# A change to a kernel

A Trainium2 kernel in raw Bass. Each change is traced through the code before it is run; then its result is given, and at the end why.

## The inputs

The reference program's inputs, by name, type and shape:

~~~text
L0_attn_x: float32 [2, 2048, 128]
L0_attn_Wq: float32 [128, 128]
L0_attn_Wk: float32 [128, 128]
L0_attn_Wv: float32 [128, 128]
L0_attn_Wo: float32 [128, 128]
L0_attn_Wf: float32 [16, 128]
L0_attn_delta: float32 [16]
L0_attn_norm_weight: float32 [128]
L0_ffn_Wr: float32 [8, 128]
L0_ffn_W1: float32 [8, 512, 128]
L0_ffn_W2: float32 [8, 128, 512]
L0_ffn_W3: float32 [8, 512, 128]
~~~

## The kernel

This version passes the check below. Parts that the changes do not touch are left out, as marked.

~~~python
from contextlib import ExitStack
import numpy as np
import concourse.bass as bass
from concourse import mybir
F32 = mybir.dt.float32
F16 = mybir.dt.float16
BF16 = mybir.dt.bfloat16
I32 = mybir.dt.int32
ALU = mybir.AluOpType
ACT = mybir.ActivationFunctionType
AX_X = mybir.AxisListType.X
P = 128
BATCH, SEQ, D = 2, 2048, 128
TOK = BATCH * SEQ
NCH = TOK // P
CPB = NCH // BATCH
H, HD = 16, 8
SUB = 64
NS = P // SUB
E, FF = 8, 512
FB = FF // P
R = E - 1
GRP = 4
NGRP = NCH // GRP
NBLK = NCH + R - 1
ROW = D + 1
LN_EPS, RMS_EPS = 1e-5, 1e-6
WS = 64.0
QS = 2.0 * WS
OS = QS * QS * WS
BIG = -1.0e30
DROWS = 3 * H + 3 * NS + SUB
NLB, NSEL = 3 * H, 3 * NS
COLS = {}
# ... lines 35 to 40 left out
NCONST = _at
NKEPT = COLS["smask"][1]
# ... lines 43 to 47 left out
    def put(name, v):
        a, b = COLS[name]
        c[:, a:b] = v
# ... lines 51 to 76 left out
    def bits(a):
        return (np.ascontiguousarray(a).view(np.uint32) >> 16).astype(np.uint16)
    return bits(left), bits(right.reshape(DROWS, H * SUB))
def build(nc, x, wqkv, wo, wrf, delta, nw, w13, w2, const, dleft, dright, out,
          qk_scr, lb_scr, xsort, ytok):
    dleft, dright = dleft.bitcast(BF16), dright.bitcast(BF16)
    with ExitStack() as ctx:
        def sb(name, shape, dt=F32):
            return ctx.enter_context(nc.sbuf_tensor(name, shape, dt))
        def sem(name):
            return ctx.enter_context(nc.semaphore(name))
        def wait(eng, s, value):
            if isinstance(value, int) and value <= 0:
                return
            eng.wait_ge(s, value)
        def at(eng, value):
            return value if isinstance(value, int) else eng.snap(value)
        def loop(eng, count, body, peel=1, start=0):
            for i in range(start, start + peel):
                body(i)
            if start + peel < count:
                with eng.Fori(start + peel, count) as i:
                    body(i)
        class Region:
            def __init__(self, name, kib):
                self.tensor, self.at, self.size = sb(name, [P, kib * 256]), 0, kib * 256
            def take(self, shape, dt=F32):
                per = 1 if dt in (F32, I32) else 2
                n = int(np.prod(shape[1:]))
                words = -(-n // per)
                a = self.at
                self.at += words
                assert self.at <= self.size, (self.at, self.size)
                v = self.tensor[0:shape[0], a:a + words]
                if dt != F32:
                    v = v.bitcast(dt)
                names = "abcd"[:len(shape) - 1]
                if len(shape) > 2:
                    v = v.rearrange(f"p ({' '.join(names)}) -> p {' '.join(names)}",
                                    **{k: m for k, m in zip(names[1:], shape[2:])})
                return v
            def again(self, at=0):
                self.at = at
        PS = ctx.enter_context(nc.psum_tensor("PS", [P, 8, 512], F32))
        kept_cst = sb("kept_cst", [P, NKEPT])
        w2_first = sb("w2_first", [P, FB, D])
        x_sb = sb("x_sb", [P, NCH, D])
        rows = sb("rows", [P, NCH, ROW])
        attn = rows[:, :, 0:D]
# ... lines 126 to 129 left out
        sdec = sb("sdec", [P, NCH, H])
        dec = sb("dec", [P, NCH * NS])
        small = sb("small", [P, 12, NCH])
        mean_var = sb("mean_var", [P, 2, GRP, 2])
        stats = sb("stats", [P, 2, GRP, 6])
        g0, g1, ssq, sdv, rstd = (small[:, k, :] for k in range(5))
        rmax, rsum, ptop, den, den2, oscore, slot = (small[:, k, :] for k in range(5, 12))
        slot_i = sb("slot_i", [P, NCH], I32)
        expert = sb("expert", [1, NBLK], I32)
        ids = sb("ids", [P, NBLK], I32)
        eps = sb("eps", [P, 3])
        eps_ln, eps_rms, one = eps[:, 0:1], eps[:, 1:2], eps[:, 2:3]
        wrf_sb = sb("wrf_sb", [P, E + H])
        delta_sb = sb("delta_sb", [P, H])
        nw_sb = sb("nw_sb", [P, 1])
# ... lines 145 to 147 left out
        Z = Region("Z", 48)
# ... lines 149 to 172 left out
        def cc(name):
            a, b = COLS[name]
            return kept_cst[:, a:b] if b <= NKEPT else early_cst[:, a - NKEPT:b - NKEPT]
        C = Region("C", 44)
# ... lines 177 to 197 left out
        o_sb = C.take([P, 2, D])
        squares = C.take([P, 2, D])
# ... lines 200 to 204 left out
        C.again()
        silu = C.take([P, 2, FF])
        hid = C.take([P, 2, FF])
        ysb = C.take([P, 2, D])
        yt = C.take([P, NCH, D])
        C.again(late)
        xrow = C.take([P, 2, ROW])
        xsh = C.take([P, 2, P], F16)
# ... lines 213 to 216 left out
            def __missing__(self, name):
                self[name] = sem(name)
                return self[name]
        S = Sems()
        NCONSTDMA = 4
        lg = PS[:, 2:4, :].rearrange("p b (c n) -> p (b c) n", n=2 * 512 // NCH)
        rank_ps = PS[:, 4, 0:NCH * R].rearrange("p (c e) -> p c e", e=R)
        ntok_ps = PS[:, 4, NCH * R:2 * NCH * R].rearrange("p (c e) -> p e c", e=R)
        def chunk(i, b, k=0):
            return ((b - k) % 2) * CPB + i + (b - k) // 2
        LEAD = 4
        NQ = 8
        def share(q):
            return slice(q * NCH // NQ, (q + 1) * NCH // NQ)
        block = ctx.enter_context(nc.Block())
        @block.sync
        def _(sp):
            def load_x(i):
                for u in range(4):
                    gs = bass.ds(at(sp, (4 * i + u) * GRP), GRP)
                    wait(sp, S[f"x_in{u}"], 16 * i)
                    sp.dma_start(x_sb[:, gs, :], x.rearrange("(c p) d -> p c d", p=P)[:, gs, :]
                                 ).then_inc(S[f"x_in{u}"], 16)
            loop(sp, NGRP // 4, load_x)
            def load_w(i):
                for u in range(4):
                    e = at(sp, 4 * i + u)
                    wait(sp, S["w_lo"], 4 * i + u - 3)
                    sp.dma_start(wstage[:, u, :, :], w13[:, bass.ds(e, 1)].rearrange("p o w f -> p (o w) f")
                                 ).then_inc(S[f"stage_in{u}"], 16)
# ... lines 247 to 255 left out
            def store_parts(g):
                v = g % 4
                sp.wait_ge(S["qk_hi"], 2 * g + 2)
                sp.wait_ge(S["qk_lo"], 2 * g + 2)
                if g == 4:
                    sp.wait_ge(S["qk_out0"], 16)
                    load_stack(0, 0)
                    for b in range(2):
                        load_exponents(chunk(0, b), b)
                sp.dma_start(qk_scr[g * GRP:(g + 1) * GRP].rearrange("c k r i -> r (c k) i"),
                             parts[:, v].rearrange("p c k i -> p (c k) i")).then_inc(S[f"qk_out{v}"], 16)
            def load_stack(cs, b):
                of_chunk = qk_scr[bass.ds(cs, 1)].rearrange("o k r i -> (o k) r i")
                sp.dma_start(qk_st[b][0:2 * HD], of_chunk.rearrange("(t k) (d h) i -> (k d) t (h i)", k=2, h=H)
                             ).then_inc(S[f"st_in{b}"], 16)
                sp.dma_start(qk_st[b][2 * HD:3 * HD], of_chunk[0::3].rearrange("t (d h) i -> d t (h i)", h=H)
                             ).then_inc(S[f"st_in{b}"], 16)
            def load_exponents(cs, b):
                sp.dma_start(dR[NLB:NLB + NSEL, b, :],
                             lb_scr[:, bass.ds(cs, 1)].rearrange("p o s h i -> (p o) s (h i)")
                             ).then_inc(S[f"dr_in{b}"], 16)
            def store_exponents():
                sp.wait_ge(S["lb_parts"], 3)
                for k in range(4):
                    for p in range(3):
                        sp.dma_start(lb_scr[p, 8 * k:8 * k + 8].rearrange("c s h i -> h (c s) i"),
                                     lbS[32 * k:32 * k + H, p, :].rearrange("p (n i) -> p n i", i=SUB)
                                     ).then_inc(S["lb_moved"], 16)
            def load_exponent_rows():
                sp.wait_ge(S["lb_moved"], 16 * 12)
                for p in range(3):
                    sp.dma_start(dL[p * H:(p + 1) * H].rearrange("p c (s i) -> p (c s) i", i=SUB),
                                 lb_scr[p].rearrange("c s h i -> h (c s) i")).then_inc(S["dl_in"], 16)
            for g in range(NGRP):
                store_parts(g)
                if g == 0:
                    store_exponents()
                if g == 1:
                    load_exponent_rows()
            def load_step(i):
                for b in range(2):
                    n, c = 2 * i + b, chunk(i, b)
# ... lines 298 to 310 left out
                        sp.wait_ge(S["qk_f32"], 2 * NGRP)
                    wait(sp, S["pe_i"], used)
                    sp.dma_start(q_now[:, b, :], qT[:, tok]).then_inc(S[f"q_in{b}"], 16)
            loop(sp, CPB, load_step)
            for b in range(2):
                sp.wait_ge(S[f"scattered{b}"], 16 * CPB)
            sp.wait_ge(S["pe_a"], 2 * NCH - 2)
            def load_rows(i):
                for u in range(2):
                    n = 2 * i + u
                    tok = bass.ds(at(sp, n * P), P)
                    wait(sp, S["xs_ps"], n - 1)
                    wait(sp, S["id_copied"], n - 1)
                    sp.dma_start(xrow[:, u, :], xsort[tok, :]).then_inc(S[f"xrow_in{u}"], 16)
            load_rows(0)
            for b in range(2):
                sp.wait_ge(S[f"q_in{b}"], 16 * CPB)
            sp.dma_start(w2_sb[:, 1:E], w2[:, 1:E]).then_inc(S["w2_in"], 16)
            loop(sp, NBLK // 2, load_rows, peel=0, start=1)
            for u in range(2):
                sp.wait_ge(S[f"y_out{u}"], 16 * (NBLK // 2))
            token_rows = [t[0:TOK].rearrange("(c p) d -> p c d", p=P) for t in (ytok, out)]
            for q in range(NQ):
                sp.dma_start(yt[:, share(q)], token_rows[0][:, share(q)]).then_inc(S[f"yt_in{q}"], 16)
            for q in range(NQ):
                sp.wait_ge(S["dve_out"], (q + 1) * NCH // NQ)
                sp.dma_start(token_rows[1][:, share(q)], yt[:, share(q)]).then_inc(S["stored"], 16)
            sp.wait_ge(S["stored"], 16 * NQ)
        @block.gpsimd
        def _(pool):
            pool.memset(zero, 0.0).then_inc(S["pool_init"], 1)
# ... lines 342 to 347 left out
            def low(i):
                for u in range(2):
                    g = 2 * i + u
                    cols = bass.ds(g * GRP * P, GRP * P)
                    pool.wait_ge(S["xnT_sb"], g + 1)
                    pool.wait_ge(S["xh_ready"], g + 1)
                    pool.tensor_tensor(xl[:, cols], xnT[:, u, :], xh[:, cols], ALU.subtract).then_inc(S["xl_ready"], 1)
            loop(pool, NGRP // 2, low)
            pool.dma_start(xsort.rearrange("(p n) r -> p n r", n=NBLK), zero).then_inc(S["init_out"], 16)
            pool.wait_ge(S["lbT_sb"], 1)
            pool.wait_ge(S["tot_ps"], 1)
# ... lines 359 to 361 left out
            def low_parts():
                def group(i):
                    for v in range(4):
                        g = 4 * i + v
                        cols = bass.ds(g * GRP * P, GRP * P)
                        wait(pool, S[f"qk_out{v}"], 16 * i)
                        for t, src in ((0, qT[:, cols]), (1, kT[:, v, :])):
                            pool.wait_ge(S["qk_hi"], 2 * g + 1 + t)
                            pool.tensor_tensor(parts[:, v, :, 1 + t, :], src.rearrange("p (c i) -> p c i", i=P),
                                               parts[:, v, :, 3 * t, :], ALU.subtract).then_inc(S["qk_lo"], 1)
                loop(pool, NGRP // 4, group)
            pool.wait_ge(S["const_in"], 16 * NCONSTDMA)
            pool.wait_ge(S["init_out"], 16)
            pool.wait_ge(S["slots"], 1)
            low_parts()
            pool.wait_ge(S["decays"], 3)
# ... lines 378 to 382 left out
            def scatter(n):
                b, c = n % 2, chunk(n // 2, n % 2)
                wait(pool, S[f"scattered{b}"], 16 * (n // 2))
                pool.indirect_dma_start(xsort, bass.IndirectOffsetOnAxis(ap=slot_i[:, c:c + 1], axis=0),
                                        rows[:, c, :], None).then_inc(S[f"scattered{b}"], 16)
            for n in range(NCH):
                b, c = n % 2, chunk(n // 2, n % 2)
                wait(pool, S["pe_u"], n - 1)
                pool.tensor_tensor(kd[:, b, :].rearrange("p (d h) -> p d h", h=H),
                                   k2[:, c, :].rearrange("p (d h) -> p d h", h=H),
                                   sdec[:, c, :].unsqueeze(1).broadcast_to([P, HD, H]),
                                   ALU.mult).then_inc(S["pool_kd"], 1)
                wait(pool, S["pe_av"], n - 1)
                pool.tensor_tensor(v2[:, b, :].rearrange("p (h s e) -> p h s e", s=NS, e=HD),
                                   v_sb[:, c, :].rearrange("p (h e) -> p h e", e=HD).unsqueeze(2)
                                   .broadcast_to([P, H, NS, HD]),
                                   cc("smask").unsqueeze(1).unsqueeze(3).broadcast_to([P, H, NS, HD]),
                                   ALU.mult).then_inc(S["pool_v2"], 1)
                for k in range(n + LEAD if n else 0, min(n + LEAD + 1, NCH)):
                    scatter(k)
            for n in range(NBLK):
                pool.wait_ge(S["y_sb"], n + 1)
                pool.wait_ge(S["id_copied"], n + 1)
                pool.indirect_dma_start(ytok, bass.IndirectOffsetOnAxis(ap=ids[:, n:n + 1], axis=0),
                                        ysb[:, n % 2, :], None).then_inc(S[f"y_out{n % 2}"], 16)
                c = n - LEAD
                if c == 0:
                    pool.wait_ge(S["rms"], 1)
                if 0 <= c < NCH:
                    pool.tensor_scalar(attn[:, c, :], attn[:, c, :], rstd[:, c:c + 1], None, ALU.mult
                                       ).then_inc(S["pool_attn"], 1)
                    pool.wait_ge(S["pool_attn"], c + 1)
                    pool.tensor_tensor(x_sb[:, c, :], x_sb[:, c, :], attn[:, c, :], ALU.add).then_inc(S["x_done"], 1)
        @block.scalar
        def _(act):
            for dst, src in ((kept_cst[:], const[:, 0:NKEPT]), (wrf_sb[:], wrf), (early_cst, const[:, NKEPT:NCONST]),
                             (delta_sb[:], delta.partition_broadcast(P))):
                act.dma_start(dst, src).then_inc(S["const_in"], 16)
            act.wait_ge(S["eps_set"], 3)
            def deviation(g):
                gs = slice(g * GRP, (g + 1) * GRP)
                act.wait_ge(S["ln_aggr"], g + 1)
                act.activation(sdv[:, gs], mean_var[:, g % 2, :, 1], ACT.Sqrt, bias=eps_ln).then_inc(S["ln_sd"], 1)
            deviation(0)
            for g in range(NGRP):
# ... lines 428 to 432 left out
                wait(act, S["xl_ready"], g - 1)
                act.activation(xnT[:, u, :], PS[:, u, :], ACT.Copy).then_inc(S["xnT_sb"], 1)
                act.activation(xh[:, g * GRP * P:(g + 1) * GRP * P], PS[:, u, :], ACT.Copy).then_inc(S["xh_ready"], 1)
                act.wait_ge(S[f"stage_in{g % 4}"], 16 * (g // 4) + 16)
                act.activation(w13h[:, g, :, 0, :], wstage[:, g % 4, :, :], ACT.Copy, scale=WS).then_inc(S["w_hi"], 1)
            act.wait_ge(S["weights_in"], 16 * 4)
            act.activation(wqh[:], wraw.rearrange("p w d -> p (w d)"), ACT.Copy, scale=WS).then_inc(S["wq_hi"], 1)
            act.wait_ge(S["forget_abs"], 1)
            act.activation(ze, ze, ACT.Exp).then_inc(S["forget_exp"], 1)
# ... lines 442 to 455 left out
            def exponent_part(p):
                act.wait_ge(S["lb_rest"], p)
                act.activation(lbS[:, p, :], lbT, ACT.Copy).then_inc(S["lb_parts"], 1)
# ... lines 459 to 483 left out
            def attend(i):
                for b in range(2):
                    n = 2 * i + b
                    known = isinstance(n, int)
                    def has(k):
                        return not known or 0 <= n - k < NCH
                    def decays(half):
                        act.wait_ge(S["pe_d"], 2 * n + half + 1)
                        wait(act, S["dve_p"], 2 * n + half - 1)
                        act.activation(ebuf[:, half, :], PS[:, 0, :], ACT.Exp).then_inc(S["act_e"], 1)
                    if has(0):
                        decays(0)
                    if has(3):
# ... lines 497 to 499 left out
                        act.activation(attn[:, bass.ds(chunk(i, b, 3), 1), :].rearrange("p o d -> p (o d)"),
                                       PS[:, 6 + u, 256:384], ACT.Copy).then_inc(S["act_attn"], 1)
                    if has(0):
                        decays(1)
                        act.wait_ge(S["g_a"], n + 1)
                        wait(act, S["g_y"], n - 1)
                        act.activation(hid0[:, b, :], PS[:, 2, :], ACT.Tanh, scale=0.5 / WS).then_inc(S["g_tanh"], 1)
                    if has(2):
                        wait(act, S["act_ss"], n - 3)
                        act.wait_ge(S["dve_o"], n - 1)
                        act.activation(squares[:, b, :], o_sb[:, b, :], ACT.Square,
                                       accum_out=ssq[:, bass.ds(chunk(i, b, 2), 1)]).then_inc(S["act_ss"], 1)
                        act.wait_ge(S["pe_t"], n - 1)
                        wait(act, S["pe_w"], n - 3)
                        act.activation(oT[:, b, :], PS[:, 4 + b, 384:512], ACT.Copy).then_inc(S["act_ot"], 1)
            act.wait_ge(S["lb_moved"], 16 * 12)
            act.wait_ge(S["qk_lo"], 2 * NGRP)
            act.wait_ge(S["k2_ready"], NGRP)
            def sorted_hi(n, u):
                act.wait_ge(S["xs_ps"], n + 1)
                wait(act, S["f_b"], n - 1)
                wait(act, S["xs_lo"], n - 1)
                act.activation(xsh[:, u, :], PS[:, u, 0:P], ACT.Copy).then_inc(S["xs_hi"], 1)
            loop(act, CPB, attend, peel=2)
            sorted_hi(0, 0)
            sorted_hi(1, 1)
            attend(CPB)
            act.wait_ge(S["pe_w"], NCH)
            act.wait_ge(S["scattered1"], 16 * CPB)
            act.activation(attn[:, NCH - 1, :], PS[:, 7, 256:384], ACT.Copy).then_inc(S["act_attn"], 1)
            def silu_of(n, u):
                act.wait_ge(S["f_a"], n + 1)
                wait(act, S["f_h"], n - 1)
                act.activation(silu[:, u, :], PS[:, 2 + 4 * u, :], ACT.Silu, scale=1.0 / WS).then_inc(S["f_silu"], 1)
            def y_copy(n, u, turn):
                act.wait_ge(S["f_y"], n + 1)
                wait(act, S[f"y_out{u}"], 16 * turn)
                act.activation(ysb[:, u, :], PS[:, 4 + u, 0:D], ACT.Copy).then_inc(S["y_sb"], 1)
            def routed(i):
                for v in range(2):
                    n, u = 2 * i + 1 + v, (1 + v) % 2
                    sorted_hi(n + 1, 1 - u)
                    silu_of(n, u)
                    y_copy(n - 1, 1 - u, i)
            act.wait_ge(S["dve_p"], 2 * NCH)
            silu_of(0, 0)
            routed(0)
            act.wait_ge(S["act_ss"], NCH)
            act.activation(sdv, ssq, ACT.Sqrt, scale=1.0 / D, bias=eps_rms).then_inc(S["rms_sd"], 1)
            loop(act, NBLK // 2 - 1, routed, start=1)
            silu_of(NBLK - 1, 1)
            y_copy(NBLK - 2, 0, NBLK // 2 - 1)
            y_copy(NBLK - 1, 1, NBLK // 2 - 1)
        @block.vector
        def _(dve):
            count = {}
            def link(ins, name):
                count[name] = count.get(name, 0) + 1
                ins.then_inc(S[name], 1)
                dve.wait_ge(S[name], count[name])
            dve.memset(eps_ln, LN_EPS).then_inc(S["eps_set"], 1)
            dve.memset(eps_rms, RMS_EPS * OS * OS).then_inc(S["eps_set"], 1)
            dve.memset(one, 1.0).then_inc(S["eps_set"], 1)
            dve.memset(lf[:, NCH * H:], 0.0)
            assert NGRP == E
# ... lines 565 to 577 left out
            def low_w(e):
                dve.wait_ge(S["w_hi"], e + 1)
                dve.scalar_tensor_tensor(w13h[:, e, :, 1, :], wstage[:, e % 4, :, :], WS, w13h[:, e, :, 0, :],
                                         ALU.mult, ALU.subtract).then_inc(S["w_lo"], 1)
            statistics(0)
            for g in range(NGRP):
# ... lines 584 to 602 left out
            link(dve.tensor_scalar(zm, zf, 0.0, None, ALU.min), "forget")
            dve.scalar_tensor_tensor(ze, zm, 2.0, zf, ALU.mult, ALU.subtract).then_inc(S["forget_abs"], 1)
            link(dve.tensor_copy(rl, lg[:, :, 0:E]), "router")
            link(dve.tensor_reduce(rmax, rl, AX_X, ALU.max), "router")
# ... lines 607 to 615 left out
            link(dve.scalar_tensor_tensor(den2, rsum, 1e-9, den, ALU.mult, ALU.max), "router")
            link(dve.reciprocal(den, den2), "router")
            dve.scalar_tensor_tensor(g0, rexp[:, :, 0], 0.5 / (WS * WS), den, ALU.mult, ALU.mult).then_inc(S["gates"], 1)
            dve.scalar_tensor_tensor(g1, ptop, 1.0 / WS, den, ALU.mult, ALU.mult).then_inc(S["gates"], 1)
            link(dve.tensor_tensor(eq, eq, cc("order").unsqueeze(1).broadcast_to([P, NCH, R]), ALU.mult), "router")
            link(dve.tensor_reduce(oscore, eq, AX_X, ALU.max), "router")
            dve.tensor_tensor(oh, eq, oscore.unsqueeze(2).broadcast_to([P, NCH, R]), ALU.is_equal).then_inc(S["onehot"], 1)
            dve.wait_ge(S["wq_hi"], 1)
            dve.wait_ge(S["weights_in"], 16 * 4)
            dve.scalar_tensor_tensor(wql[:], wraw.rearrange("p w d -> p (w d)"), WS, wqh[:],
                                     ALU.mult, ALU.subtract).then_inc(S["wq_lo"], 1)
            dve.tensor_scalar(wo_sb[:], wo_raw, nw_sb[:, 0:1], None, ALU.mult).then_inc(S["wo_ready"], 1)
            dve.wait_ge(S["rank_ps"], 1)
            link(dve.tensor_copy(tt, ntok_ps), "router")
# ... lines 630 to 673 left out
            dve.wait_ge(S["decays"], 3)
            dve.wait_ge(S["gates"], 2)
            dve.wait_ge(S["qk_lo"], 2 * NGRP)
            link(dve.memset(state[:, :, 0, :], 0.0), "state_zero")
            def finish(i, b):
                n = 2 * i + b
                u, c = (b - 1) % 2, chunk(i, b, 1)
                dve.wait_ge(S["pe_i"], n)
                dve.wait_ge(S["dve_s1"], n)
                dve.scalar_tensor_tensor(state[:, u, 0, :], state[:, u, 1, :], dec[:, bass.ds(c * NS + 1, 1)],
                                         um[:, u, 1, :], ALU.mult, ALU.add).then_inc(S["dve_s0"], 1)
                dve.wait_ge(S["pe_av"], n)
                wait(dve, S["dve_o"], n - 1)
                dve.tensor_tensor(o1.rearrange("p (h d) -> p h d", d=HD),
                                  PS[:, 4 + u, 256:384].rearrange("p (h d) -> p h d", d=HD),
                                  elb[:, bass.ds(c, 1), :].rearrange("p o h -> p (o h)").unsqueeze(2).broadcast_to([P, H, HD]),
                                  ALU.mult).then_inc(S["dve_o1"], 1)
                dve.wait_ge(S["dve_o1"], n)
                wait(dve, S["pe_t"], n - 2)
                wait(dve, S["act_ss"], n - 2)
                av = PS[0:SUB, 4 + u, 0:2 * D].rearrange("p (h s e) -> p h s e", s=NS, e=HD)
                for s in range(NS):
                    tok = slice(s * SUB, (s + 1) * SUB)
                    last = dve.tensor_tensor(o_sb[tok, u, :].rearrange("p (h e) -> p h e", e=HD),
                                             o1[tok, :].rearrange("p (h e) -> p h e", e=HD),
                                             av[:, :, s, :], ALU.add)
                last.then_inc(S["dve_o"], 1)
                dve.wait_ge(S["g_y"], n)
                cx = bass.ds(n - 1, 1)
                x_rows = x_sb[:, cx, :].rearrange("p o d -> p (o d)")
                dve.scalar_tensor_tensor(x_rows, PS[:, 6 + u, 384:512], g0[:, cx], x_rows,
                                         ALU.mult, ALU.add).then_inc(S["dve_y"], 1)
            def attend(i):
                for b in range(2):
                    n, c = 2 * i + b, chunk(i, b)
                    for half in range(2):
# ... lines 710 to 715 left out
                        dve.tensor_tensor(pbuf[:, b, half * 512:(half + 1) * 512], ebuf[:, half, :], PS[:, 1, :],
                                          ALU.mult).then_inc(S["dve_p"], 1)
                    dve.wait_ge(S["g_tanh"], n + 1)
                    dve.scalar_tensor_tensor(hid0[:, b, :], hid0[:, b, :], 1.0, PS[:, 2, :], ALU.add, ALU.mult
                                             ).then_inc(S["g_silu"], 1)
                    dve.wait_ge(S["g_silu"], n + 1)
                    dve.wait_ge(S["g_b"], n + 1)
                    dve.tensor_tensor(hid0[:, b, :], hid0[:, b, :], PS[:, 3, :], ALU.mult).then_inc(S["g_h"], 1)
                    dve.wait_ge(S["pe_u"], n + 1)
                    wait(dve, S["dve_s0"], n - 1)
                    dve.tensor_tensor(um[:, b].rearrange("p s (h e) -> p s h e", e=HD),
                                      PS[:, 6 + b, 0:2 * D].rearrange("p (h s e) -> p s h e", s=NS, e=HD),
                                      cc("hmask").unsqueeze(1).unsqueeze(3).broadcast_to([P, NS, H, HD]),
                                      ALU.mult).then_inc(S["dve_um"], 1)
                    dve.wait_ge(S["dve_um"], n + 1)
                    wait(dve, S["pe_i"], n - 1)
                    dve.scalar_tensor_tensor(state[:, b, 1, :], state[:, b, 0, :], dec[:, bass.ds(c * NS, 1)],
                                             um[:, b, 0, :], ALU.mult, ALU.add).then_inc(S["dve_s1"], 1)
                    if not (isinstance(n, int) and n == 0):
                        finish(i, b)
            def sorted_lo(n, u, turn):
                dve.wait_ge(S[f"xrow_in{u}"], 16 * turn + 16)
                dve.tensor_copy(ids[:, bass.ds(n, 1)], xrow[:, u, D:ROW].bitcast(I32)).then_inc(S["id_copied"], 1)
                dve.wait_ge(S["xs_hi"], n + 1)
                wait(dve, S["f_b"], n - 1)
                dve.tensor_tensor(xsl[:, u, :], PS[:, u, 0:P], xsh[:, u, :], ALU.subtract).then_inc(S["xs_lo"], 1)
# ... lines 742 to 745 left out
            def hidden(n, u):
                dve.wait_ge(S["f_silu"], n + 1)
                dve.wait_ge(S["f_b"], n + 1)
                wait(dve, S["f_y"], n - 1)
                dve.tensor_tensor(hid[:, u, :], silu[:, u, :], PS[:, 3 + 4 * u, :], ALU.mult).then_inc(S["f_h"], 1)
            def routed(i):
                for v in range(2):
                    n, u = 2 * i + 1 + v, (1 + v) % 2
                    sorted_lo(n + 1, 1 - u, i + 1)
                    hidden(n, u)
            hidden(0, 0)
            routed(0)
            dve.wait_ge(S["rms_sd"], 1)
            dve.reciprocal(rstd, sdv).then_inc(S["rms"], 1)
            loop(dve, NBLK // 2 - 1, routed, peel=0, start=1)
            hidden(NBLK - 1, 1)
            dve.wait_ge(S["x_done"], NCH)
            for q in range(NQ):
                dve.wait_ge(S[f"yt_in{q}"], 16)
                for c in range(NCH)[share(q)]:
                    dve.scalar_tensor_tensor(yt[:, c, :], yt[:, c, :], g1[:, c:c + 1], x_sb[:, c, :],
                                             ALU.mult, ALU.add).then_inc(S["dve_out"], 1)
        @block.tensor
        def _(pe):
            def mm(out_, lhsT, rhs, start=True, stop=True):
                return pe.matmul(out_, lhsT, rhs, start=start, stop=stop)
            def split_product(out_, a_hi, a_lo, b_hi, b_lo):
                mm(out_, a_hi, b_hi, True, False)
                mm(out_, a_hi, b_lo, False, False)
                return mm(out_, a_lo, b_hi, False, True)
# ... lines 776 to 830 left out
            def up(e, w, bank, hi, lo):
                for f in range(FB):
                    cols = slice(f * P, (f + 1) * P)
                    wt = [w13h[:, bass.ds(e, 1), w, part, cols].rearrange("p o f -> p (o f)") for part in range(2)]
                    last = split_product(PS[:, bank, cols], wt[0], wt[1], hi, lo)
                return last
            def down(weights, hidden, out_):
                for f in range(FB):
                    last = mm(out_, hidden[:, f * P:(f + 1) * P], weights[:, f, :], f == 0, f == FB - 1)
                return last
# ... lines 841 to 849 left out
            def step(i, b):
                n = 2 * i + b
                known = isinstance(n, int)
                def has(k):
                    return not known or 0 <= n - k < NCH
                u = 1 - b
                if has(0):
                    def weights(half):
                        pe.wait_ge(S[f"dr_in{b}"], 16 * i + 16)
                        wait(pe, S["act_e"], 2 * n + half)
                        mm(PS[:, 0, :], dL[:, bass.ds(chunk(i, b), 1), :].rearrange("p o t -> p (o t)"),
                           dR[:, b, half * 512:(half + 1) * 512]).then_inc(S["pe_d"], 1)
                        pe.wait_ge(S[f"st_in{b}"], 32 * i + 32)
                        wait(pe, S["dve_p"], 2 * n + half)
                        for h in range(half * H // 2, (half + 1) * H // 2):
                            for s in range(NS):
                                sub = slice(s * SUB, (s + 1) * SUB)
                                tok = slice(h * P + s * SUB, h * P + (s + 1) * SUB)
                                last = mm(PS[sub, 1, (h % 8) * SUB:(h % 8 + 1) * SUB],
                                          qk_st[b][:, 1, tok], qk_st[b][:, 0, tok])
                        last.then_inc(S["pe_a"], 1)
                    weights(0)
                    tok = bass.ds(n * P, P)
                    wait(pe, S["g_silu"], n)
                    up(0, 0, 2, xh[:, tok], xl[:, tok]).then_inc(S["g_a"], 1)
                    wait(pe, S["g_h"], n)
                    up(0, 1, 3, xh[:, tok], xl[:, tok]).then_inc(S["g_b"], 1)
                    weights(1)
                if has(2):
                    pe.wait_ge(S["dve_o"], n - 1)
                    wait(pe, S["act_ot"], n - 3)
                    pe.transpose(PS[:, 4 + b, 384:512], o_sb[:, b, :], cc("ident")).then_inc(S["pe_t"], 1)
                if has(0):
                    pe.wait_ge(S["pool_kd"], n + 1)
                    pe.wait_ge(S["pool_v2"], n + 1)
                    wait(pe, S["dve_um"], n - 1)
                    wait(pe, S["act_attn"], n - 3)
                    wait(pe, S["dve_y"], n - 1)
                    mm(PS[:, 6 + b, 0:2 * D], kd[:, b, :], v2[:, b, :]).then_inc(S["pe_u"], 1)
                if has(1):
# ... lines 890 to 911 left out
            def attend(i):
                for b in range(2):
                    step(i, b)
            def turn_rows(n, u, turn):
                pe.wait_ge(S[f"xrow_in{u}"], 16 * turn + 16)
                wait(pe, S["xs_lo"], n - 1)
                pe.transpose(PS[:, u, 0:P], xrow[:, u, 0:D], cc("ident")).then_inc(S["xs_ps"], 1)
            UNROLL = 12
            block_expert = [pe.alloc_register(f"block_expert{k}") for k in range(UNROLL + 1)]
            def experts_of(n, count):
                pe.load(block_expert[:count], expert[0:1, bass.ds(n, count)])
                return [pe.snap(reg, min_val=1, max_val=E - 1) for reg in block_expert[:count]]
            def up_routed(n, u, e):
                pe.wait_ge(S["xs_hi"], n + 1)
                pe.wait_ge(S["xs_lo"], n + 1)
                wait(pe, S["f_silu"], n - 1)
                wait(pe, S["f_h"], n - 1)
                for w in range(2):
                    up(e, w, 2 + 4 * u + w, xsh[:, u, :], xsl[:, u, :]).then_inc(S["f_" + "ab"[w]], 1)
            def down_routed(n, u, e):
                pe.wait_ge(S["f_h"], n + 1)
                wait(pe, S["y_sb"], n - 1)
                down(w2_sb[:, bass.ds(e, 1)].rearrange("p o f d -> p (o f) d"), hid[:, u, :], PS[:, 4 + u, 0:D]
                     ).then_inc(S["f_y"], 1)
# ... lines 936 to 947 left out
            def routed(i):
                for v in range(UNROLL):
                    n, u = UNROLL * i + 1 + v, (1 + v) % 2
                    turn_rows(n + 1, 1 - u, UNROLL // 2 * i + (v + 2) // 2)
                    if v == 0:
                        e = experts_of(UNROLL * i, UNROLL + 1)
                    up_routed(n, u, e[v + 1])
                    down_routed(n - 1, 1 - u, e[v])
# ... lines 956 to 961 left out
def kernel(L0_attn_x, L0_attn_Wq, L0_attn_Wk, L0_attn_Wv, L0_attn_Wo, L0_attn_Wf, L0_attn_delta,
# ... lines 963 to 980 left out
    }
    nc = bacc.Bacc("TRN2", target_bir_lowering=False, num_devices=1)
    args = [nc.dram_tensor(n, a.shape, mybir.dt.from_np(a.dtype), kind="ExternalInput").ap() for n, a in arrays.items()]
    args.append(nc.dram_tensor("out", (TOK, D), F32, kind="ExternalOutput").ap())
    for n, shape, dt in (("qk_scr", (NCH, 4, D, P), F16), ("lb_scr", (3, NCH, NS, H, SUB), BF16),
                         ("xsort", (NBLK * P, ROW), F32), ("ytok", (TOK + NBLK * P, D), F32)):
        args.append(nc.dram_tensor(n, shape, dt, kind="Internal").ap())
    build(nc, *args)
    r = run_bass_kernel_spmd(nc, [arrays], core_ids=[0])
    return np.asarray(r.results[0]["out"]).reshape(BATCH, SEQ, D)
~~~

## The check

Each version is built for the chip and then run in the instruction-level simulator with its race detector on. The run must end, and the outputs must be finite and agree with the reference within bounds. A version can fail by a data race, a semaphore race, a deadlock, NaN or inf, wrong values, a read of memory that it has not written, or a refusal by the build. The simulator fills memory that was never written with NaN and refuses most reads of bytes that still belong to an earlier tile. The race detector takes semaphore waits and drains, with what follows from them, as order. Queue order serves between TensorE's matmuls and transposes, except in the row-tile case below; on another engine it does not order a compute instruction's write after an earlier compute instruction's read, whatever the distance. It also counts as data races, when nothing orders them, two engines on one PSUM bank and 32-partition quadrant, reads included; two matmuls from different row tiles of one tiling mode into one bank and quadrant; and two Pool instructions in which different Q7 cores both read or both write the same 16 partitions, the cores being counted from each operand's start partition. A wait on an engine's compute instruction covers its earlier compute instructions. Most reads of SBUF or PSUM bytes last written under another tensor's name are refused, padding included.

## Change 1, to the kernel above

~~~diff
--- before.py
+++ after.py
@@ -23,7 +23,7 @@
 GRP = 4
 NGRP = NCH // GRP
 NBLK = NCH + R - 1
-ROW = D + 1
+ROW = D + 2
 LN_EPS, RMS_EPS = 1e-5, 1e-6
 WS = 64.0
 QS = 2.0 * WS
@@ -78,7 +78,7 @@
         return (np.ascontiguousarray(a).view(np.uint32) >> 16).astype(np.uint16)
     return bits(left), bits(right.reshape(DROWS, H * SUB))
 def build(nc, x, wqkv, wo, wrf, delta, nw, w13, w2, const, dleft, dright, out,
-          qk_scr, lb_scr, xsort, ytok):
+          qk_scr, lb_scr, xsort):
     dleft, dright = dleft.bitcast(BF16), dright.bitcast(BF16)
     with ExitStack() as ctx:
         def sb(name, shape, dt=F32):
@@ -130,6 +130,7 @@
         sdec = sb("sdec", [P, NCH, H])
         dec = sb("dec", [P, NCH * NS])
         small = sb("small", [P, 12, NCH])
+        gate_sb = sb("gate_sb", [P, NBLK])
         mean_var = sb("mean_var", [P, 2, GRP, 2])
         stats = sb("stats", [P, 2, GRP, 6])
         g0, g1, ssq, sdv, rstd = (small[:, k, :] for k in range(5))
@@ -138,7 +139,7 @@
         expert = sb("expert", [1, NBLK], I32)
         ids = sb("ids", [P, NBLK], I32)
         eps = sb("eps", [P, 3])
-        eps_ln, eps_rms, one = eps[:, 0:1], eps[:, 1:2], eps[:, 2:3]
+        eps_ln, minus_half, one = eps[:, 0:1], eps[:, 1:2], eps[:, 2:3]
         wrf_sb = sb("wrf_sb", [P, E + H])
         delta_sb = sb("delta_sb", [P, H])
         nw_sb = sb("nw_sb", [P, 1])
@@ -205,8 +206,7 @@
         C.again()
         silu = C.take([P, 2, FF])
         hid = C.take([P, 2, FF])
-        ysb = C.take([P, 2, D])
-        yt = C.take([P, NCH, D])
+        ysb = C.take([P, 4, D])
         C.again(late)
         xrow = C.take([P, 2, ROW])
         xsh = C.take([P, 2, P], F16)
@@ -225,9 +225,7 @@
         def chunk(i, b, k=0):
             return ((b - k) % 2) * CPB + i + (b - k) // 2
         LEAD = 4
-        NQ = 8
-        def share(q):
-            return slice(q * NCH // NQ, (q + 1) * NCH // NQ)
+        YBUF, STORE_LAG = 4, 6
         block = ctx.enter_context(nc.Block())
         @block.sync
         def _(sp):
@@ -311,7 +309,13 @@
                         sp.wait_ge(S["qk_f32"], 2 * NGRP)
                     wait(sp, S["pe_i"], used)
                     sp.dma_start(q_now[:, b, :], qT[:, tok]).then_inc(S[f"q_in{b}"], 16)
-            loop(sp, CPB, load_step)
+                    if not (isinstance(n, int) and n < STORE_LAG):
+                        store_base(n - STORE_LAG, at(sp, chunk(i, b, STORE_LAG)))
+            def store_base(n, c):
+                sp.wait_ge(S["x_done"], n + 1)
+                sp.dma_start(out[bass.ds(c * P, P), :], x_sb[:, bass.ds(c, 1), :].rearrange("p o d -> p (o d)")
+                             ).then_inc(S["base_out"], 16)
+            loop(sp, CPB, load_step, peel=STORE_LAG // 2)
             for b in range(2):
                 sp.wait_ge(S[f"scattered{b}"], 16 * CPB)
             sp.wait_ge(S["pe_a"], 2 * NCH - 2)
@@ -326,16 +330,13 @@
             for b in range(2):
                 sp.wait_ge(S[f"q_in{b}"], 16 * CPB)
             sp.dma_start(w2_sb[:, 1:E], w2[:, 1:E]).then_inc(S["w2_in"], 16)
-            loop(sp, NBLK // 2, load_rows, peel=0, start=1)
-            for u in range(2):
-                sp.wait_ge(S[f"y_out{u}"], 16 * (NBLK // 2))
-            token_rows = [t[0:TOK].rearrange("(c p) d -> p c d", p=P) for t in (ytok, out)]
-            for q in range(NQ):
-                sp.dma_start(yt[:, share(q)], token_rows[0][:, share(q)]).then_inc(S[f"yt_in{q}"], 16)
-            for q in range(NQ):
-                sp.wait_ge(S["dve_out"], (q + 1) * NCH // NQ)
-                sp.dma_start(token_rows[1][:, share(q)], yt[:, share(q)]).then_inc(S["stored"], 16)
-            sp.wait_ge(S["stored"], 16 * NQ)
+            load_rows(1)
+            for n in range(NCH - STORE_LAG, NCH):
+                store_base(n, chunk(n // 2, n % 2))
+            loop(sp, NBLK // 2, load_rows, peel=0, start=2)
+            for u in range(YBUF):
+                sp.wait_ge(S[f"y_out{u}"], 16 * len(range(u, NBLK, YBUF)))
+            sp.wait_ge(S["base_out"], 16 * NCH)
         @block.gpsimd
         def _(pool):
             pool.memset(zero, 0.0).then_inc(S["pool_init"], 1)
@@ -371,6 +372,7 @@
                                                parts[:, v, :, 3 * t, :], ALU.subtract).then_inc(S["qk_lo"], 1)
                 loop(pool, NGRP // 4, group)
             pool.wait_ge(S["const_in"], 16 * NCONSTDMA)
+            pool.wait_ge(S["eps_set"], 3)
             pool.wait_ge(S["init_out"], 16)
             pool.wait_ge(S["slots"], 1)
             low_parts()
@@ -385,6 +387,20 @@
                 wait(pool, S[f"scattered{b}"], 16 * (n // 2))
                 pool.indirect_dma_start(xsort, bass.IndirectOffsetOnAxis(ap=slot_i[:, c:c + 1], axis=0),
                                         rows[:, c, :], None).then_inc(S[f"scattered{b}"], 16)
+            def add_attention(n):
+                c = chunk(n // 2, n % 2)
+                col = slice(c, c + 1)
+                pool.wait_ge(S["act_ss"], n + 1)
+                pool.tensor_scalar(ssq[:, col], ssq[:, col], RMS_EPS * OS * OS, None, ALU.add).then_inc(S["ms"], 1)
+                pool.wait_ge(S["ms"], n + 1)
+                pool.tensor_tensor(rstd[:, col], ssq[:, col], minus_half, ALU.pow).then_inc(S["rms"], 1)
+                pool.wait_ge(S["rms"], n + 1)
+                pool.wait_ge(S["act_attn"], n + 1)
+                pool.tensor_scalar(attn[:, c, :], attn[:, c, :], rstd[:, c:c + 1], None, ALU.mult
+                                   ).then_inc(S["pool_attn"], 1)
+                pool.wait_ge(S["pool_attn"], n + 1)
+                pool.wait_ge(S["dve_y"], n + 1)
+                pool.tensor_tensor(x_sb[:, c, :], x_sb[:, c, :], attn[:, c, :], ALU.add).then_inc(S["x_done"], 1)
             for n in range(NCH):
                 b, c = n % 2, chunk(n // 2, n % 2)
                 wait(pool, S["pe_u"], n - 1)
@@ -400,19 +416,17 @@
                                    ALU.mult).then_inc(S["pool_v2"], 1)
                 for k in range(n + LEAD if n else 0, min(n + LEAD + 1, NCH)):
                     scatter(k)
+                if n >= LEAD:
+                    add_attention(n - LEAD)
+            for n in range(NCH - LEAD, NCH):
+                add_attention(n)
+            pool.wait_ge(S["base_out"], 16 * NCH)
             for n in range(NBLK):
                 pool.wait_ge(S["y_sb"], n + 1)
                 pool.wait_ge(S["id_copied"], n + 1)
-                pool.indirect_dma_start(ytok, bass.IndirectOffsetOnAxis(ap=ids[:, n:n + 1], axis=0),
-                                        ysb[:, n % 2, :], None).then_inc(S[f"y_out{n % 2}"], 16)
-                c = n - LEAD
-                if c == 0:
-                    pool.wait_ge(S["rms"], 1)
-                if 0 <= c < NCH:
-                    pool.tensor_scalar(attn[:, c, :], attn[:, c, :], rstd[:, c:c + 1], None, ALU.mult
-                                       ).then_inc(S["pool_attn"], 1)
-                    pool.wait_ge(S["pool_attn"], c + 1)
-                    pool.tensor_tensor(x_sb[:, c, :], x_sb[:, c, :], attn[:, c, :], ALU.add).then_inc(S["x_done"], 1)
+                pool.indirect_dma_start(out, bass.IndirectOffsetOnAxis(ap=ids[:, n:n + 1], axis=0),
+                                        ysb[:, n % YBUF, :], None, compute_op=ALU.add
+                                        ).then_inc(S[f"y_out{n % YBUF}"], 16)
         @block.scalar
         def _(act):
             for dst, src in ((kept_cst[:], const[:, 0:NKEPT]), (wrf_sb[:], wrf), (early_cst, const[:, NKEPT:NCONST]),
@@ -507,7 +521,7 @@
                     if has(2):
                         wait(act, S["act_ss"], n - 3)
                         act.wait_ge(S["dve_o"], n - 1)
-                        act.activation(squares[:, b, :], o_sb[:, b, :], ACT.Square,
+                        act.activation(squares[:, b, :], o_sb[:, b, :], ACT.Square, scale=D ** -0.5,
                                        accum_out=ssq[:, bass.ds(chunk(i, b, 2), 1)]).then_inc(S["act_ss"], 1)
                         act.wait_ge(S["pe_t"], n - 1)
                         wait(act, S["pe_w"], n - 3)
@@ -531,25 +545,25 @@
                 act.wait_ge(S["f_a"], n + 1)
                 wait(act, S["f_h"], n - 1)
                 act.activation(silu[:, u, :], PS[:, 2 + 4 * u, :], ACT.Silu, scale=1.0 / WS).then_inc(S["f_silu"], 1)
-            def y_copy(n, u, turn):
+            def y_copy(n, v, turn):
                 act.wait_ge(S["f_y"], n + 1)
-                wait(act, S[f"y_out{u}"], 16 * turn)
-                act.activation(ysb[:, u, :], PS[:, 4 + u, 0:D], ACT.Copy).then_inc(S["y_sb"], 1)
+                act.wait_ge(S["id_copied"], n + 1)
+                wait(act, S[f"y_out{v}"], 16 * turn)
+                act.activation(ysb[:, v, :], PS[:, 4 + v % 2, 0:D], ACT.Copy, scale=gate_sb[:, bass.ds(n, 1)]
+                               ).then_inc(S["y_sb"], 1)
             def routed(i):
-                for v in range(2):
-                    n, u = 2 * i + 1 + v, (1 + v) % 2
+                for v in range(YBUF):
+                    n, u = YBUF * i + 1 + v, (1 + v) % 2
                     sorted_hi(n + 1, 1 - u)
                     silu_of(n, u)
-                    y_copy(n - 1, 1 - u, i)
+                    y_copy(n - 1, v, i)
             act.wait_ge(S["dve_p"], 2 * NCH)
             silu_of(0, 0)
-            routed(0)
-            act.wait_ge(S["act_ss"], NCH)
-            act.activation(sdv, ssq, ACT.Sqrt, scale=1.0 / D, bias=eps_rms).then_inc(S["rms_sd"], 1)
-            loop(act, NBLK // 2 - 1, routed, start=1)
+            assert NBLK % YBUF == 2
+            loop(act, (NBLK - 2) // YBUF, routed, peel=2)
             silu_of(NBLK - 1, 1)
-            y_copy(NBLK - 2, 0, NBLK // 2 - 1)
-            y_copy(NBLK - 1, 1, NBLK // 2 - 1)
+            y_copy(NBLK - 2, 0, NBLK // YBUF)
+            y_copy(NBLK - 1, 1, NBLK // YBUF)
         @block.vector
         def _(dve):
             count = {}
@@ -558,7 +572,7 @@
                 ins.then_inc(S[name], 1)
                 dve.wait_ge(S[name], count[name])
             dve.memset(eps_ln, LN_EPS).then_inc(S["eps_set"], 1)
-            dve.memset(eps_rms, RMS_EPS * OS * OS).then_inc(S["eps_set"], 1)
+            dve.memset(minus_half, -0.5).then_inc(S["eps_set"], 1)
             dve.memset(one, 1.0).then_inc(S["eps_set"], 1)
             dve.memset(lf[:, NCH * H:], 0.0)
             assert NGRP == E
@@ -616,7 +630,7 @@
             link(dve.scalar_tensor_tensor(den2, rsum, 1e-9, den, ALU.mult, ALU.max), "router")
             link(dve.reciprocal(den, den2), "router")
             dve.scalar_tensor_tensor(g0, rexp[:, :, 0], 0.5 / (WS * WS), den, ALU.mult, ALU.mult).then_inc(S["gates"], 1)
-            dve.scalar_tensor_tensor(g1, ptop, 1.0 / WS, den, ALU.mult, ALU.mult).then_inc(S["gates"], 1)
+            dve.scalar_tensor_tensor(rows[:, :, D + 1], ptop, 1.0 / WS, den, ALU.mult, ALU.mult).then_inc(S["gates"], 1)
             link(dve.tensor_tensor(eq, eq, cc("order").unsqueeze(1).broadcast_to([P, NCH, R]), ALU.mult), "router")
             link(dve.tensor_reduce(oscore, eq, AX_X, ALU.max), "router")
             dve.tensor_tensor(oh, eq, oscore.unsqueeze(2).broadcast_to([P, NCH, R]), ALU.is_equal).then_inc(S["onehot"], 1)
@@ -699,7 +713,7 @@
                                              av[:, :, s, :], ALU.add)
                 last.then_inc(S["dve_o"], 1)
                 dve.wait_ge(S["g_y"], n)
-                cx = bass.ds(n - 1, 1)
+                cx = bass.ds(c, 1)
                 x_rows = x_sb[:, cx, :].rearrange("p o d -> p (o d)")
                 dve.scalar_tensor_tensor(x_rows, PS[:, 6 + u, 384:512], g0[:, cx], x_rows,
                                          ALU.mult, ALU.add).then_inc(S["dve_y"], 1)
@@ -735,7 +749,8 @@
                         finish(i, b)
             def sorted_lo(n, u, turn):
                 dve.wait_ge(S[f"xrow_in{u}"], 16 * turn + 16)
-                dve.tensor_copy(ids[:, bass.ds(n, 1)], xrow[:, u, D:ROW].bitcast(I32)).then_inc(S["id_copied"], 1)
+                dve.tensor_copy(gate_sb[:, bass.ds(n, 1)], xrow[:, u, D + 1:ROW])
+                dve.tensor_copy(ids[:, bass.ds(n, 1)], xrow[:, u, D:D + 1].bitcast(I32)).then_inc(S["id_copied"], 1)
                 dve.wait_ge(S["xs_hi"], n + 1)
                 wait(dve, S["f_b"], n - 1)
                 dve.tensor_tensor(xsl[:, u, :], PS[:, u, 0:P], xsh[:, u, :], ALU.subtract).then_inc(S["xs_lo"], 1)
@@ -754,17 +769,8 @@
                     sorted_lo(n + 1, 1 - u, i + 1)
                     hidden(n, u)
             hidden(0, 0)
-            routed(0)
-            dve.wait_ge(S["rms_sd"], 1)
-            dve.reciprocal(rstd, sdv).then_inc(S["rms"], 1)
-            loop(dve, NBLK // 2 - 1, routed, peel=0, start=1)
+            loop(dve, NBLK // 2 - 1, routed)
             hidden(NBLK - 1, 1)
-            dve.wait_ge(S["x_done"], NCH)
-            for q in range(NQ):
-                dve.wait_ge(S[f"yt_in{q}"], 16)
-                for c in range(NCH)[share(q)]:
-                    dve.scalar_tensor_tensor(yt[:, c, :], yt[:, c, :], g1[:, c:c + 1], x_sb[:, c, :],
-                                             ALU.mult, ALU.add).then_inc(S["dve_out"], 1)
         @block.tensor
         def _(pe):
             def mm(out_, lhsT, rhs, start=True, stop=True):
@@ -869,7 +875,7 @@
                                           qk_st[b][:, 1, tok], qk_st[b][:, 0, tok])
                         last.then_inc(S["pe_a"], 1)
                     weights(0)
-                    tok = bass.ds(n * P, P)
+                    tok = bass.ds(chunk(i, b) * P, P)
                     wait(pe, S["g_silu"], n)
                     up(0, 0, 2, xh[:, tok], xl[:, tok]).then_inc(S["g_a"], 1)
                     wait(pe, S["g_h"], n)
@@ -981,10 +987,10 @@
     }
     nc = bacc.Bacc("TRN2", target_bir_lowering=False, num_devices=1)
     args = [nc.dram_tensor(n, a.shape, mybir.dt.from_np(a.dtype), kind="ExternalInput").ap() for n, a in arrays.items()]
-    args.append(nc.dram_tensor("out", (TOK, D), F32, kind="ExternalOutput").ap())
+    args.append(nc.dram_tensor("out", (TOK + NBLK * P, D), F32, kind="ExternalOutput").ap())
     for n, shape, dt in (("qk_scr", (NCH, 4, D, P), F16), ("lb_scr", (3, NCH, NS, H, SUB), BF16),
-                         ("xsort", (NBLK * P, ROW), F32), ("ytok", (TOK + NBLK * P, D), F32)):
+                         ("xsort", (NBLK * P, ROW), F32)):
         args.append(nc.dram_tensor(n, shape, dt, kind="Internal").ap())
     build(nc, *args)
     r = run_bass_kernel_spmd(nc, [arrays], core_ids=[0])
-    return np.asarray(r.results[0]["out"]).reshape(BATCH, SEQ, D)
+    return np.asarray(r.results[0]["out"])[:TOK].reshape(BATCH, SEQ, D)
~~~

### Trace

1. The diff, in order.
- `ROW` goes 129 to 130: `rows`, `xrow`, `xsort`, and `zero` if it follows `ROW`.
- `ytok` goes; `out` grows to TOK + NBLK*P rows, and the host keeps the first TOK.
- `gate_sb` [128, 38] is new; `eps_rms` becomes `minus_half`.
- `ysb` has 4 slots, `yt` is gone; `share` and `NQ` become `YBUF, STORE_LAG = 4, 6`.
- SP: `store_base` in and after `load_step`, semaphore `base_out`; final yt loads and stores removed.
- Pool: wait on `eps_set`; `add_attention` (`ms`, `rms`, `pool_attn`, `x_done`); accumulating scatter into `out`, `y_out0..3`.
- ScalarE: Square scaled; `y_copy` scaled by the gate; `routed` four wide.
- VectorE: gate into `rows[:, :, D + 1]`, gate copied from `xrow`, `cx` by chunk, end loop removed. TensorE: `tok` by chunk.

2. Chunk numbering. NCH = 32, CPB = 16, NBLK = 38. Step n = 2i+b uses chunk(i,b): n=0 is 0, n=1 is 16, n=31 is 31. TensorE `tok` now starts at chunk*128 in `xh`/`xl`, which are laid out in natural order. `finish` at n=1 (i=0, b=1) has c = chunk(0,1,1) = 0; at n=32 it has 16+16-1 = 31. `x_sb`, `g0` and `tok` therefore name one chunk.

3. Pool's norm. The square's `scale=D ** -0.5` makes `ssq` the mean square; adding `RMS_EPS * OS * OS` and raising to -0.5 equals the old sqrt and reciprocal. Are the links in place? Chunk m's sum is the (m+1)th `act_ss`; Pool waits for m+1, then `ms`, `rms` and `pool_attn`. The attention copy for m is at ScalarE step m+3, the (m+1)th `act_attn`, and `dve_y` likewise; both are waited for. `minus_half` is behind `eps_set` 3. All operands are SBUF and start at partition 0, so GpSimd may take them. The Trainium skill does not say whether its `pow` is accepted.

4. Can the waits in Pool and SP form a circle? Pool step n runs `add_attention(n-4)`, which needs ScalarE step n-1. That needs TensorE steps up to n-1, whose `kd` and `v2` Pool has issued. SP at n, after its loads, waits for x_done n-5, from Pool step n-2, which needs ScalarE step n-3 and loads SP issued earlier. First use: peel 3 covers n=0..5 with no store; n=6 stores chunk(3,0,6)=0 and waits for x_done 1. Middle: n=20 stores chunk 7 after 15. Last in loop: n=31 stores m=25 after 26. Lines 298 to 310 are partly hidden, but the visible stores follow the loads of their step.

5. The tail. `load_rows(1)` needs xs_ps 2 and id_copied 2, then SP waits for x_done 27..32. `act_attn` 32 follows `sorted_hi(1, 1)` and `attend(CPB)`, which need only rows 0 and 1. Rows 4 onward load after the stores, and nothing before `act_attn` 32 needs them. `y_copy` 0..3 need no `y_out`, so Pool may sit on `base_out` 512 meanwhile. No circle appears.

6. `y_copy` counts. routed(0): n-1 = 0..3 into slots 0..3, turn 0. routed(1): 4..7, waits for 16. routed(8): 32..35, waits for 128. Then 36 and 37 in slots 0 and 1 wait for 144. Bank `4 + v % 2` matches block parity. SP's ends are 160, 160, 144, 144, as `len(range(u, 38, 4))*16`. Each slot's next scatter follows the wait on its previous one, so the increments do not mix.

7. Gate path. `rows[:, :, D + 1]` is written on VectorE before the later router work; Pool waits for `slots` before scattering. Where `slots` is raised lies in left-out lines; its name and `slot_i` fit the router chain after this write. `sorted_lo` writes `gate_sb`, then `ids` with `id_copied`; the wait on that covers the gate copy for ScalarE, and for SP's reuse of `xrow`. If left-out lines write `zero[:, :, D:ROW]`, that would matter; it cannot be read here.

8. The widened `ysb`, words 2048 to 2559 of C, sits on attention storage. `f_y` follows `f_h` and TensorE's finished attention, so earlier users are done before slots 2 and 3 are written. Printed growth elsewhere in C is two words for `xrow`; the total cannot be formed. `base_out` is waited for only at its full total by Pool and SP, so mixed increments cannot satisfy it early.

9. Ordering on `out`. Base stores and accumulates touch the same rows; `pool.wait_ge(S["base_out"], 16 * NCH)` comes before every scatter. The Trainium skill warns that an accumulating DMA reads its destination and writes it later, and that repeated indices lose addends. A token is in one slot, so real rows are disjoint between blocks.

10. Which rows are accumulated into, and who wrote them? 38*128 = 4864 slots carry 4096 tokens, so 768 slots are padding. Every block scatters all 128 ids. In the passing version padding went into `ytok`, of TOK + NBLK*P rows, and only `t[0:TOK]` was read back; the extra rows were write-only. `out` takes the same size, so the padding ids evidently fall in rows 4096 and up.

11. Base stores cover `out[bass.ds(c * P, P), :]` for c = 0..31, rows 0..4095 only. No printed line writes rows 4096 to 8959. Does anything spare them? A padding gate of zero makes the addend zero, but `compute_op=ALU.add` still reads the old row. With never-written memory filled with NaN, NaN + 0 is NaN. The host's `[:TOK]` drops those rows from the result but does not remove the read. The iota or similar that sets padding ids is left out; if the runner hands `out` over zeroed, the read is harmless, and no line shows that.

12. Weighing. Chunk numbering, semaphore counts, ring reuse and queue order close. What stays open is the accumulate on 768 rows of `out` that nothing writes first, met on every schedule at the first block holding padding. The forecast is a read of unwritten memory, with real uncertainty over the output buffer's initial state and whether a dropped row counts.

Verdict before the run: it reads memory that it has not written, or goes out of bounds (chance of passing: 47 in 100).

### Result

The version passed the check. It also gave the right result on a Trainium2 chip.

## Why change 1 passed

A near version deadlocked:

~~~text
DeadlockException: Deadlock detected!
simulate(): machine quiescent with 18 timeline(s) still parked — deadlock:
  core 0 I-1523: parked on SemWait { wait: SyncWait { sync_type: semaphore, id: 134, ant_name: Some("xs_ps"), wait_mode: sem_ge_imm, wait_value: Some(1), wait_reg: None }, receive_overhead_ns: 8 }
  core 0 I-2320: parked on SemWait { wait: SyncWait { sync_type: semaphore, id: 136, ant_name: Some("xrow_in0"), wait_mode: sem_ge_imm, wait_value: Some(16), wait_reg: None }, receive_overhead_ns: 7 }
[cut]
~~~

From that version to this one:

~~~diff
--- before.py
+++ after.py
@@ -317,6 +317,4 @@
                              ).then_inc(S["base_out"], 16)
             loop(sp, CPB, load_step, peel=STORE_LAG // 2)
-            for n in range(NCH - STORE_LAG, NCH):
-                store_base(n, chunk(n // 2, n % 2))
             for b in range(2):
                 sp.wait_ge(S[f"scattered{b}"], 16 * CPB)
@@ -333,5 +331,8 @@
                 sp.wait_ge(S[f"q_in{b}"], 16 * CPB)
             sp.dma_start(w2_sb[:, 1:E], w2[:, 1:E]).then_inc(S["w2_in"], 16)
-            loop(sp, NBLK // 2, load_rows, peel=0, start=1)
+            load_rows(1)
+            for n in range(NCH - STORE_LAG, NCH):
+                store_base(n, chunk(n // 2, n % 2))
+            loop(sp, NBLK // 2, load_rows, peel=0, start=2)
             for u in range(YBUF):
                 sp.wait_ge(S[f"y_out{u}"], 16 * len(range(u, NBLK, YBUF)))
~~~

The riskiest place is where SP puts the last six base stores. `store_base` waits for `x_done` n+1. ScalarE's loop over `attend` ends at step 31, whose `has(3)` part copies the chunk of step 28 (chunk 14), so `act_attn` stands at 29. Next come `sorted_hi(0, 0)` and `sorted_hi(1, 1)`; only then do `attend(CPB)` and the last copy raise it to 32. `sorted_hi(0, 0)` waits for `xs_ps` 1, from TensorE's `turn_rows`, which waits for `xrow_in0` 16, from SP's `load_rows(0)`.

The near version stored n = 26..31 before `load_rows(0)`. SP would stop at n = 29, waiting for `x_done` 30, and the circle closes. The message shows both links: I-1523 parked on `xs_ps` 1, likely ScalarE, and I-2320 on `xrow_in0` 16, likely TensorE or VectorE. SP's own wait is not among the printed lines.

Here `load_rows(0)` and `load_rows(1)` come before the stores. The second waits only for `xs_ps` and `id_copied` up to 2, which rows 0 and 1 supply. The rule comes from the code: an in-order queue must not wait for work that needs its own later load.

The trace in hindsight. Step 11 went wrong: "No printed line writes rows 4096 to 8959" is a true count, but it was taken for a failing read. Step 12 rested its forecast on two things it had named as uncertain: that the NaN fill and the refusal reach the external `out`, and that spare rows count as outputs. The passing run shows that this accumulate is not refused; it does not show what those rows held. The printed code had half the answer: no instruction reads `out` back except each accumulate into its own row, and the host returns `[:TOK]`, so a spare row cannot reach rows 0 to 4095. The chip's right result agrees. If the runner leaves `out` unfilled, the passing version does have the unwritten read, and it does no harm there.

Step 5 went to the real risk and its counts hold: `xs_ps` 2, `id_copied` 2, rows 4 onward after the stores. It did not say that `act_attn` stops at 29 without rows 0 and 1, which is what makes the position decisive. The counts of steps 4 and 6 recount correctly.

To carry over. When waits for late results are inserted in a queue that also issues loads, follow each wait's producer chain to see whether it needs a load behind that wait. When an accumulate touches rows nothing wrote, also ask whether any returned value depends on them.
